# A change to a kernel

A Trainium2 kernel in Tile for eight cores. Each change is traced through the code before it is run; then its result is given, and at the end why.

## The inputs

From the reference program:

~~~python
kernel_name = 'mk_seq_postln_d1_jaxref_r8_f17f9a'
~~~

The reference program's inputs, by name, type and shape, before any split over the cores:

~~~text
L0_attn_x: bfloat16 [1, 1024, 512]
L0_attn_wq: bfloat16 [512, 4096]
L0_attn_wk: bfloat16 [512, 1024]
L0_attn_wv: bfloat16 [512, 1024]
L0_attn_wo: bfloat16 [4096, 512]
L0_ffn_ln_w: bfloat16 [512]
L0_ffn_gate_w: bfloat16 [1792, 512]
L0_ffn_up_w: bfloat16 [1792, 512]
L0_ffn_down_w: bfloat16 [512, 1792]
~~~

## The kernel

This version passes the check below.

~~~python
import numpy as np
import ml_dtypes
import concourse.bass as bass
from concourse import mybir
BF = mybir.dt.bfloat16
F32 = mybir.dt.float32
ALU = mybir.AluOpType
ACTF = mybir.ActivationFunctionType
ET = mybir.EngineType
T, HID, HD, NH = 1024, 512, 128, 4
GROUPS = [list(range(8))]
IT = 112
RMS_EPS = 1e-5
LN_EPS = 1e-5
SCALE = float(1.0 / np.sqrt(HD))
RL_LO, RL_HI = float(np.exp(-60.0)), float(np.exp(40.0))
T0 = (5, 0)
NT = (3, 5)
M = (48, 80)
def input_shard_spec():
    c = ("core_a", "core_b", "hbm")
    return {
        "L0_attn_wq": (None, c),
        "L0_attn_wk": (None, c),
        "L0_attn_wv": (None, c),
        "L0_attn_wo": (c, None),
        "L0_ffn_ln_w": (c,),
        "L0_ffn_gate_w": (None, c),
        "L0_ffn_up_w": (None, c),
        "L0_ffn_down_w": (None, c),
    }
def _rope_tables():
    THETA, FACTOR, HI_FF, LO_FF, ORIG_MAX = (500000.0, 8.0, 4.0, 1.0, 1024)
    inv = 1.0 / THETA ** (np.arange(0, HD, 2, dtype=np.float64) / HD)
    wavelen = 2.0 * np.pi / inv
    low_wl = ORIG_MAX / LO_FF
    high_wl = ORIG_MAX / HI_FF
    smooth = (ORIG_MAX / wavelen - LO_FF) / (HI_FF - LO_FF)
    scaled = np.where(wavelen > low_wl, inv / FACTOR, inv)
    mid = (wavelen <= low_wl) & (wavelen >= high_wl)
    scaled = np.where(mid, (1 - smooth) * inv / FACTOR + smooth * inv, scaled)
    inv = scaled.astype(np.float32)
    pos = np.arange(T, dtype=np.float32)
    fr = pos[:, None] * inv[None, :]
    emb = np.concatenate([fr, fr], axis=-1)
    return np.cos(emb).T.copy(), np.sin(emb).T.copy()
def _sel():
    sel = np.zeros((128, 5, 80), np.float32)
    for p in range(128):
        for t in range(5):
            sel[p, t, 16 * t + p % 16] = 1.0
    return sel.reshape(128, 400).astype(ml_dtypes.bfloat16)
def kernel(tc, ins, outs):
    nc = tc.nc
    out = outs[0]
    x = ins["L0_attn_x"]
    cos_np, sin_np = _rope_tables()
    sin_np[64:128] *= -1.0
    tab = nc.inline_tensor(
        np.concatenate([cos_np, sin_np], axis=1).astype(ml_dtypes.bfloat16), name="ropetab"
    )
    cst = nc.inline_tensor(_sel(), name="constmats")
    with (
        tc.sbuf_pool(name="w", bufs=1) as wp,
        tc.sbuf_pool(name="pt", bufs=4) as pp,
        tc.sbuf_pool(name="tmp", bufs=2) as tp,
        tc.psum_pool(name="ps_s", bufs=2) as ps_s,
        tc.psum_pool(name="ps_o", bufs=2) as ps_o,
        tc.psum_pool(name="ps_m", bufs=2) as ps_m,
    ):
        warm = wp.tile([128, 512], BF, name="warm")
        nc.vector.memset(warm[:], 0.0)
        warm2 = wp.tile([128, 1], BF, name="warm2")
        ident_t = wp.tile([128, 128], BF, name="ident")
        ident = ident_t[:]
        mask_t = wp.tile([128, 128], BF, name="mask")
        mask = mask_t[:]
        sel = wp.tile([128, 5, 80], BF, name="sel")
        x_sb = wp.tile([128, 8, HID], BF, name="x_sb")
        wq = wp.tile([128, 4, 512], BF, name="wq")
        wk = wp.tile([128, 4, 128], BF, name="wk")
        wv = wp.tile([128, 4, 128], BF, name="wv")
        wo = wp.tile([128, 4, 512], BF, name="wo")
        tabs = wp.tile([128, 2, T], BF, name="tabs")
        gw = wp.tile([128, 7, 128], BF, name="gw")
        uw = wp.tile([128, 7, 128], BF, name="uw")
        dw = wp.tile([128, 4, 2 * IT], BF, name="dw")
        dwp = wp.tile([128, 4, 14, 16], BF, name="dwp")
        lnw = wp.tile([128, 1], BF, name="lnw")
        xres = [wp.tile([M[c], HID], BF, name=f"xres{c}") for c in range(2)]
        nc.gpsimd.memset(ident, 1.0)
        nc.gpsimd.affine_select(
            ident, ident, pattern=[[1, 128]], compare_op=ALU.is_equal, fill=0.0, base=0, channel_multiplier=-1
        )
        nc.gpsimd.memset(mask, 1.0)
        nc.gpsimd.affine_select(
            mask, mask, pattern=[[1, 128]], compare_op=ALU.is_ge, fill=0.0, base=0, channel_multiplier=-1
        )
        slab = wp.tile([128, 2, 7, 128], BF, name="slab")
        wall = wp.tile([128, 8, 1792], BF, name="wall")
        dslab = wp.tile([IT, 1024], BF, name="dslab")
        dwall = wp.tile([128, 7, 1024], BF, name="dwall")
        pieces = (((0, 1), (2,)), ((0, 1, 2, 3, 4),))
        send = [[wp.tile([128, len(p), HID], BF, name=f"send{c}{i}") for i, p in enumerate(pieces[c])] for c in (0, 1)]
        recv = [[wp.tile([128, len(p), HID], BF, name=f"recv{c}{i}") for i, p in enumerate(pieces[c])] for c in (0, 1)]
        RW = (HID, HID + 16)
        res = [wp.tile([M[c], RW[c]], BF, name=f"res{c}") for c in range(2)]
        gat = [wp.tile([M[c], 8, RW[c]], BF, name=f"gat{c}") for c in range(2)]
        rls = wp.tile([128, NH, 8], F32, name="rls")
        bad = wp.tile([128, 32], F32, name="bad")
        badc = wp.tile([128, 1], BF, name="badc")
        ones = wp.tile([128, 80], BF, name="ones")
        flag_f = wp.tile([1, 1], F32, name="flag_f")
        flag = wp.tile([1, 1], mybir.dt.int32, name="flag")
        nc.gpsimd.memset(ones[:], 1.0)
        nc.gpsimd.memset(res[1][:, HID:], 0.0)
        mhalf = wp.tile([80, 1], F32, name="mhalf")
        nc.gpsimd.memset(mhalf[:], -0.5)
        lnwc = wp.tile([128, 1], F32, name="lnwc")
        v1 = wp.tile([128, 8, 129], BF, name="v1")
        nc.gpsimd.memset(v1[:, :, 128:129], 1.0)
        xT = wp.tile([128, 4, T], BF, name="xT")
        kq = wp.tile([128, 1 + NH, T], BF, name="kq")
        aT = [wp.tile([128, NH, 128 * NT[c]], BF, name=f"aT{c}") for c in range(2)]
        shared = [wall[:], dwall[:], gat[0][:], gat[1][:]] + [r[:] for rc in recv for r in rc]
        cx = {}
        with (
            tc.collective(replica_groups=GROUPS, shared_outs=shared, sems=6) as cc,
            tc.manual_schedule(engines={ET.PE, ET.SP, ET.Activation}),
        ):
            cx["cc"], cx["sems"] = cc, cc.sems
            xv = x[0].rearrange("(t p) h -> p t h", p=128)
            tabv = tab[:, :].rearrange("p (c t) -> p c t", c=2)
            def load_x(eng, t, n=1):
                eng.dma_start(out=x_sb[:, t : t + n, :], in_=xv[:, t : t + n, :])
            load_x(nc.sync, 0)
            load_x(nc.scalar, 1)
            load_x(nc.sync, 2)
            load_x(nc.scalar, 3)
            nc.sync.dma_start(out=wk[:], in_=ins["L0_attn_wk"].rearrange("(p k) n -> p k n", p=128))
            nc.scalar.dma_start(out=wq[:], in_=ins["L0_attn_wq"].rearrange("(p k) n -> p k n", p=128))
            nc.sync.dma_start(out=tabs[:, :, 0:512], in_=tabv[:, :, 0:512])
            load_x(nc.sync, 4, 2)
            load_x(nc.sync, 6, 2)
            nc.sync.dma_start(out=wv[:], in_=ins["L0_attn_wv"].rearrange("(p k) n -> p k n", p=128))
            nc.sync.dma_start(out=tabs[:, :, 512:1024], in_=tabv[:, :, 512:1024])
            def load_gu():
                for b in range(2):
                    nc.sync.dma_start(
                        out=lnw[64 * b : 64 * b + 64, :], in_=ins["L0_ffn_ln_w"].rearrange("(p o) -> p o", o=1)
                    )
                nc.gpsimd.tensor_scalar_mul(lnwc[:], lnw[:], float((1.0 + RMS_EPS) ** -0.5))
                for wt, key in ((gw, "L0_ffn_gate_w"), (uw, "L0_ffn_up_w")):
                    nc.sync.dma_start(
                        out=wt[:].rearrange("p j c -> p (j c)"),
                        in_=ins[key].rearrange("(p n) h -> p (n h)", p=128),
                    )
            def load_dw():
                nc.sync.dma_start(out=dw[:], in_=ins["L0_ffn_down_w"].rearrange("(k p) n -> p k n", p=128))
                nc.gpsimd.tensor_copy(dwp[:].rearrange("p k n i -> p k i n"), dw[:].rearrange("p k (i n) -> p k i n", n=14))
            def load_rest():
                nc.sync.dma_start(out=wo[:], in_=ins["L0_attn_wo"].rearrange("(k p) n -> p k n", p=128))
                nc.sync.dma_start(out=sel[:], in_=cst[:, :].rearrange("p (t m) -> p t m", t=5))
                pid = nc.sync.partition_id()
                xr = x[0].rearrange("(m r) h -> m r h", r=8)
                for c in (1, 0):
                    nc.sync.dma_start(
                        out=xres[c][:],
                        in_=xr[16 * T0[c] : 16 * T0[c] + M[c], bass.ds(pid, 1), :].rearrange("m r h -> m (r h)"),
                    )
            nc.scalar.activation(warm2[:], warm[:, 0:1], ACTF.Exp)
            pw = ps_m.tile([128, 512], F32, name="psm")
            for _ in range(5):
                nc.tensor.matmul(pw[:], warm[:, 0:128], warm[:], start=True, stop=True)
            st = {}
            def xtr(t):
                pool, name = ((ps_s, "pss"), (ps_m, "psm"), (ps_s, "pss"), (ps_o, "pso"))[t // 2]
                pt = pool.tile([128, 4, 128], BF, name=name)
                for k in range(4):
                    nc.tensor.transpose(pt[:, k, :], x_sb[:, t, k : HID : 4], ident)
                if t in (0, 2, 3):
                    nc.vector.tensor_copy(xT[:, :, bass.ts(t, 128)], pt[:])
                else:
                    nc.scalar.copy(xT[:, :, bass.ts(t, 128)], pt[:])
            def proj_rope(i, half, psum, pool_t1=False):
                pool, name = psum
                raw = tp.tile([128, 2, 512], BF, name="raw")
                t1 = tp.tile([128, 2, 512], BF, name="t1")
                t2 = tp.tile([128, 2, 512], BF, name="t2")
                for b in range(2):
                    ii, hf = (i + b, half) if half is not None else (i, b)
                    ps = pool.tile([128, 512], F32, name=name)
                    for k in range(4):
                        w = wk[:, k, :] if ii == 0 else wq[:, k, 128 * ii - 128 : 128 * ii]
                        nc.tensor.matmul(ps[:], w, xT[:, k, bass.ts(hf, 512)], start=k == 0, stop=k == 3)
                    cos, sin = (tabs[:, a, bass.ts(hf, 512)] for a in range(2))
                    nc.scalar.copy(raw[:, b], ps[:])
                    (nc.gpsimd if pool_t1 else nc.vector).tensor_mul(t1[:, b], raw[:, b], cos)
                    nc.vector.tensor_mul(t2[0:64, b], raw[64:128, b], sin[64:128])
                    nc.vector.tensor_mul(t2[64:128, b], raw[0:64, b], sin[0:64])
                    nc.vector.tensor_add(kq[:, ii, bass.ts(hf, 512)], t1[:, b], t2[:, b])
            def vproj(g):
                pv = ps_m.tile([128, 4, 128], F32, name="psm")
                for t in range(4):
                    for k in range(4):
                        nc.tensor.matmul(
                            pv[:, t, :], xT[:, k, bass.ts(4 * g + t, 128)], wv[:, k, :], start=k == 0, stop=k == 3
                        )
                nc.scalar.copy(v1[:, 4 * g : 4 * g + 4, 0:128], pv[:])
            def slab_gu(wi, wt):
                pt = ps_m.tile([128, 7, 128], BF, name="psm")
                for j in range(7):
                    nc.tensor.transpose(pt[:, j, :], wt[:, j, :], ident)
                nc.vector.tensor_scalar(slab[:, wi], pt[:], lnwc[:], None, op0=ALU.mult)
            def slab_d():
                pt = ps_s.tile([IT, 2, 512], BF, name="pss")
                for a in range(2):
                    for k in range(4):
                        nc.tensor.transpose(
                            pt[:, a, bass.ts(k, 128)],
                            dwp[:, k, 7 * a : 7 * a + 7, :].rearrange("p n i -> p (n i)"), ident,
                        )
                nc.vector.tensor_copy(dslab[:], pt[:].rearrange("p a b -> p (a b)"))
            def gather_w():
                cc, sems = cx["cc"], cx["sems"]
                inc = cc.remote_dma_broadcast_einops(
                    wall[:], slab[:].rearrange("p w j c -> p (w j c)").rearrange_multi_partition("(n i) c -> n i c", i=16),
                    remote_sem=sems[0], repeat="R n i c -> S (R i) n c",
                )
                inc += cc.remote_dma_broadcast_einops(
                    dwall[:], dslab[:].rearrange_multi_partition("(n i) c -> n i c", i=16), remote_sem=sems[0],
                    repeat="R n i c -> S (R i) n c",
                )
                cc.wait_inc(sems[0], inc, acquire=[wall[:], dwall[:]])
            PLAN = {
                1: (
                    ([(0, 0, 0, 0, 4), (1, 0, 1, 1, 3)], (0, 4, 2)),
                    (
                        [(0, 0, 2, 2, 2), (0, 2, 3, 3, 1), (0, 3, 0, 4, 1)]
                        + [(1, 0, 4, 4, 1), (1, 1, 1, 4, 1), (1, 2, 2, 4, 1), (1, 3, 3, 4, 1)],
                        (0, 2, 3),
                    ),
                ),
                0: (
                    ([(0, 0, 0, 5, 3), (1, 0, 1, 5, 3)], None),
                    ([(0, 0, 2, 5, 3), (1, 0, 3, 5, 3)], None),
                    ([(0, 0, 4, 5, 3), (1, 0, 5, 5, 3)], (3, 1, 1)),
                    ([(0, 0, 6, 6, 2), (0, 2, 7, 7, 1)], (0, 2, 2)),
                ),
            }
            def s_group(c, h, g):
                if g == 0:
                    st[c, h] = dict(P=pp.tile([128, 2816], BF, name="P"), at={}, tot=0)
                d = st[c, h]
                blocks, diag = PLAN[c][g]
                ps = ps_s.tile([128, 2, 512], F32, name="pss")
                n0 = sum(b[4] for b in blocks if b[0] == 0)
                n1 = sum(b[4] for b in blocks if b[0] == 1)
                for bank, o, j, t, n in blocks:
                    nc.tensor.matmul(
                        ps[:, bank, 128 * o : 128 * (o + n)], kq[:, 0, bass.ts(j, 128)],
                        kq[:, 1 + h, 128 * t : 128 * (t + n)], start=True, stop=True,
                    )
                    for i in range(n):
                        d["at"][j, t + i] = d["tot"] + 128 * (n0 * bank + o + i)
                dst = d["P"][:, d["tot"] : d["tot"] + 128 * (n0 + n1)]
                if n0 == n1:
                    dst, src = dst.rearrange("p (b q) -> p b q", b=2), ps[:, :, 0 : 128 * n0]
                else:
                    src = ps[:].rearrange("p a b -> p (a b)")[:, 0 : 128 * (n0 + n1)]
                nc.scalar.activation(dst, src, ACTF.Exp, scale=SCALE)
                if diag:
                    o, step, n = diag
                    o = d["tot"] + 128 * o
                    blk = d["P"][:, o : o + 128 * step * n].rearrange("p (b q) -> p b q", b=n)[:, :, 0:128]
                    nc.vector.tensor_mul(blk, blk, mask.unsqueeze(1).to_broadcast([128, n, 128]))
                d["tot"] += 128 * (n0 + n1)
            def av(c, h, ts):
                d = st[c, h]
                if "an" not in d:
                    d["an"] = pp.tile([128, 5, 128], BF, name="an")
                n, t0 = len(ts), ts[0]
                po = ps_o.tile([128, 3, 129], F32, name="pso")
                for i, ti in enumerate(ts):
                    t = T0[c] + ti
                    for j in range(t + 1):
                        o = d["at"][j, t]
                        nc.tensor.matmul(po[:, i, :], d["P"][:, o : o + 128], v1[:, j, :], start=j == 0, stop=j == t)
                rl = rls[:, h, T0[c] + t0 : T0[c] + t0 + n]
                nc.vector.reciprocal(rl, po[:, 0:n, 128])
                nc.vector.tensor_mul(
                    d["an"][:, t0 : t0 + n, :], po[:, 0:n, 0:128], rl.unsqueeze(2).to_broadcast([128, n, 128])
                )
            def tr(c, h, ts, psum=(ps_m, "psm")):
                pt = psum[0].tile([128, 5, 128], BF, name=psum[1])
                n = len(ts)
                for i, t in enumerate(ts):
                    nc.tensor.transpose(pt[:, i, :], st[c, h]["an"][:, t, :], ident)
                nc.vector.tensor_copy(
                    aT[c][:, h, 128 * ts[0] : 128 * (ts[0] + n)], pt[:, 0:n, :].rearrange("p a b -> p (a b)")
                )
            def oproj(c, t):
                po = ps_m.tile([128, 512], F32, name="psm")
                for h in range(NH):
                    nc.tensor.matmul(
                        po[:], aT[c][:, h, bass.ts(t, 128)], wo[:, h, :], start=h == 0, stop=h == NH - 1
                    )
                i = [t in p for p in pieces[c]].index(True)
                dst = send[c][i][:, t - pieces[c][i][0], :]
                if c == 0 and t == 2:
                    nc.vector.tensor_copy(dst[:, 0:256], po[:, 0:256])
                    nc.scalar.copy(dst[:, 256:512], po[:, 256:512])
                elif t % 2 == 0:
                    nc.vector.tensor_copy(dst, po[:])
                else:
                    nc.scalar.copy(dst, po[:])
                if t == pieces[c][i][-1]:
                    cc, sem = cx["cc"], cx["sems"][1 + (2 if c == 1 else i)]
                    inc = cc.remote_dma_broadcast_einops(
                        recv[c][i][:].rearrange("p t h -> p (t h)"),
                        send[c][i][:].rearrange("p t h -> p (t h)"),
                        remote_sem=sem,
                        rearrange="R (a S) c -> S (R a) c",
                    )
                    cc.wait_inc(sem, inc, acquire=[recv[c][i][:]])
            def ln_stats(halves, m):
                s6 = tp.tile([80, 2, 6], F32, name="s6")
                for i in range(2):
                    nc.vector.bn_stats(s6[0:m, i], halves[i])
                mv = tp.tile([80, 2], F32, name="mv")
                nc.vector.bn_aggr(mv[0:m], s6[0:m])
                return mv
            def ln_scale(mv, m, rms, pool_nb=False):
                rs = tp.tile([80, 1], F32, name=f"rs{rms}")
                eps = LN_EPS * RMS_EPS / (1.0 + RMS_EPS) if rms else LN_EPS
                vv = tp.tile([80, 1], F32, name=f"vv{rms}")
                nc.vector.tensor_scalar_add(vv[0:m], mv[0:m, 1:2], eps)
                nc.gpsimd.tensor_tensor(rs[0:m], vv[0:m], mhalf[0:m], op=ALU.pow)
                nb = tp.tile([80, 1], F32, name=f"nb{rms}")
                if pool_nb:
                    nc.gpsimd.tensor_scalar(nb[0:m], rs[0:m], mv[0:m, 0:1], -1.0, op0=ALU.mult, op1=ALU.mult)
                else:
                    nc.vector.scalar_tensor_tensor(
                        nb[0:m], rs[0:m], -1.0, mv[0:m, 0:1], op0=ALU.mult, op1=ALU.mult
                    )
                return rs, nb
            def ln_apply(dst, halves, mv, rs, nb, m, both, perm=False):
                for i in (1, 0):
                    d, src = dst[:, bass.ts(i, 256)], halves[i]
                    if perm:
                        d = dst.rearrange("m (k r i) -> m r k i", k=4, r=8)[:, 4 * i : 4 * i + 4]
                        src = src.rearrange("m (r k i) -> m r k i", k=4, r=4)
                    if i == 0 and both:
                        nc.vector.tensor_scalar(d, src, mv[0:m, 0:1], rs[0:m], op0=ALU.subtract, op1=ALU.mult)
                    else:
                        nc.scalar.activation(d, src, ACTF.Identity, scale=rs[0:m], bias=nb[0:m])
            fs = [{}, {}]
            def ysum(c):
                m = M[c]
                if c == 1:
                    py_t = ps_m.tile([128, 2, 256], F32, name="psm")
                    halves = [py_t[0:m, i] for i in range(2)]
                else:
                    halves = []
                    for i in range(2):
                        py_t = ps_o.tile([128, 256], F32, name="pso")
                        halves.append(py_t[0:m, :])
                for i in range(2):
                    py, cs = halves[i], bass.ts(i, 256)
                    nc.tensor.matmul(py, ident[0:m, 0:m], xres[c][:, cs], start=True, stop=False)
                    for k, p in enumerate(pieces[c]):
                        for b, t in enumerate(p):
                            nc.tensor.matmul(
                                py, sel[:, t, 0:m], recv[c][k][:, b, cs], start=False, stop=t == NT[c] - 1
                            )
                mv = ln_stats(halves, m)
                fs[c].update(halves=halves, mv=mv, rms=ln_scale(mv, m, 1, c == 1), ln=ln_scale(mv, m, 0, c == 1))
            def apply(c, what):
                m, f = M[c], fs[c]
                t = tp.tile([80, HID], BF, name=what)
                rs, nb = f["rms" if what == "nx" else "ln"]
                ln_apply(t[0:m], f["halves"], f["mv"], rs, nb, m, c == 0 and what == "nx", what == "nx")
                f[what] = t
            def nxtr(c):
                m = M[c]
                pt = ps_s.tile([128, 4, 128], BF, name="pss")
                for k in range(4):
                    nc.tensor.transpose(pt[:, k, 0:m], fs[c]["nx"][0:m, bass.ts(k, 128)], ident[0:m, 0:m])
                nxT = tp.tile([128, 4, 80], BF, name="nxT")
                nc.vector.tensor_copy(nxT[:, :, 0:m], pt[:, :, 0:m])
                fs[c]["nxT"] = nxT
                fs[c]["hT"] = tp.tile([128, 14, 80], BF, name="hT")
            def gateup(c, q):
                m = M[c]
                n = min(4, 14 - 4 * q)
                nxT, hT = fs[c]["nxT"], fs[c]["hT"]
                if c == 1:
                    pg_t = ps_s.tile([128, 2, 512], F32, name="pss")
                else:
                    pool, name = ((ps_s, "pss"), (ps_o, "pso"))[q // 2]
                    pg_t = pool.tile([128, 2, 192], F32, name=name)
                for i in range(n):
                    for w in range(2):
                        for k in range(4):
                            b, o = (4 * q + i) % 2, 896 * w + 128 * ((4 * q + i) // 2)
                            nc.tensor.matmul(
                                pg_t[:, w, i * m : i * m + m], wall[:, 4 * b + k, o : o + 128], nxT[:, k, 0:m],
                                start=k == 0, stop=k == 3,
                            )
                g, u = pg_t[:, 0, 0 : n * m], pg_t[:, 1, 0 : n * m]
                th = tp.tile([128, 320], F32, name="th")
                nc.scalar.activation(th[:, 0 : n * m], g, ACTF.Silu)
                nc.vector.tensor_mul(
                    hT[:, 4 * q : 4 * q + n, 0:m],
                    th[:, 0 : n * m].rearrange("p (a b) -> p a b", a=n),
                    u.rearrange("p (a b) -> p a b", a=n),
                )
            def down(c, q):
                m = M[c]
                if q == 0:
                    pool, name = ((ps_s, "pss"), (ps_m, "psm"))[c]
                    fs[c]["pd"] = pool.tile([128, 4, 128], F32, name=name)
                pd = fs[c]["pd"]
                for i in range(4 * q, min(4 * q + 4, 14)):
                    for hc in range(4):
                        o = 512 * (i // 7) + 128 * hc
                        nc.tensor.matmul(
                            pd[:, hc, 0:m], dwall[:, i % 7, o : o + 128], fs[c]["hT"][:, i, 0:m],
                            start=i == 0 and hc == 0, stop=i == 13 and hc == 3, skip_group_check=True,
                        )
                if q == 3:
                    yT = tp.tile([128, 4, 80], BF, name="yT")
                    nc.vector.tensor_copy(yT[:, :, 0:m], pd[:, :, 0:m])
                    fs[c]["yT"] = yT
            def back(c):
                m = M[c]
                pool, name = ((ps_o, "pso"), (ps_m, "psm"))[c]
                halves = []
                for i in range(2):
                    pf_t = pool.tile([128, 256], F32, name=name)
                    pf = pf_t[0:m, :]
                    halves.append(pf)
                    nc.tensor.matmul(
                        pf, ident[0:m, 0:m], fs[c]["z"][0:m, bass.ts(i, 256)], start=True, stop=False,
                        skip_group_check=True,
                    )
                for i in range(2):
                    for b in range(2):
                        nc.tensor.matmul(
                            halves[i][:, bass.ts(b, 128)], fs[c]["yT"][:, 2 * i + b, 0:m], ident, start=False,
                            stop=b == 1, skip_group_check=True,
                        )
                mv = ln_stats(halves, m)
                ln_apply(res[c][:, 0:HID], halves, mv, *ln_scale(mv, m, 0), m, True)
                cc, sem = cx["cc"], cx["sems"][4 + c]
                inc = cc.remote_dma_broadcast_einops(gat[c][:], res[c][:], remote_sem=sem, repeat="R p c -> S p R c")
                cc.wait_inc(sem, inc, acquire=[gat[c][:]])
                ov = out[0].rearrange("(m r) h -> m r h", r=8)
                nc.sync.dma_start(out=ov[16 * T0[c] : 16 * T0[c] + m], in_=gat[c][:, :, 0:HID])
            def count_bad():
                r = rls[:].rearrange("p a b -> p (a b)")
                nc.vector.tensor_scalar(bad[:], r, RL_LO, None, op0=ALU.is_ge)
                nc.vector.scalar_tensor_tensor(bad[:], r, RL_HI, bad[:], op0=ALU.is_le, op1=ALU.mult)
                nc.vector.tensor_scalar(bad[:], bad[:], -1.0, 1.0, op0=ALU.mult, op1=ALU.add)
                with nc.allow_low_precision("a count: only whether it is zero matters"):
                    nc.vector.tensor_reduce(badc[:], bad[:], op=ALU.add, axis=mybir.AxisListType.X)
                pb = ps_m.tile([80, 1], F32, name="psm")
                nc.tensor.matmul(pb[:], ones[:], badc[:], start=True, stop=True)
                nc.vector.tensor_copy(res[1][:, HID : HID + 1], pb[:])
            def any_bad():
                nc.vector.tensor_reduce(
                    flag_f[:], gat[1][0:1, :, HID : HID + 1], op=ALU.add, axis=mybir.AxisListType.XY
                )
                nc.vector.tensor_scalar(flag_f[:], flag_f[:], 0.5, None, op0=ALU.is_ge)
                nc.vector.tensor_copy(flag[:], flag_f[:])
            def safe_attention(c, h):
                for ti in range(NT[c]):
                    t = T0[c] + ti
                    w = 128 * (t + 1)
                    ps = ps_s.tile([128, 2, 512], F32, name="pss")
                    for b in range((w + 511) // 512):
                        n = min(512, w - 512 * b)
                        nc.tensor.matmul(
                            ps[:, b, 0:n], kq[:, 1 + h, bass.ts(t, 128)], kq[:, 0, 512 * b : 512 * b + n],
                            start=True, stop=True,
                        )
                    sc = tp.tile([128, T], F32, name="sc", bufs=1)
                    nc.scalar.copy(sc[:, 0:w], ps[:].rearrange("p a b -> p (a b)")[:, 0:w])
                    nc.gpsimd.affine_select(
                        sc[:, 128 * t : w], sc[:, 128 * t : w], pattern=[[-1, 128]], compare_op=ALU.is_ge,
                        fill=-3e38, base=0, channel_multiplier=1,
                    )
                    mx = tp.tile([128, 1], F32, name="mx")
                    nc.vector.tensor_reduce(mx[:], sc[:, 0:w], op=ALU.max, axis=mybir.AxisListType.X)
                    nc.vector.tensor_scalar_mul(mx[:], mx[:], -SCALE)
                    P = pp.tile([128, 2816], BF, name="P")
                    l = tp.tile([128, 1], F32, name="l")
                    nc.scalar.activation(
                        P[:, 0:w], sc[:, 0:w], ACTF.Exp, scale=SCALE, bias=mx[:], accum_out=l[:]
                    )
                    nc.vector.reciprocal(l[:], l[:])
                    nc.vector.tensor_scalar_mul(P[:, 0:w], P[:, 0:w], l[:])
                    pt = ps_m.tile([128, T], BF, name="psm")
                    for j in range(t + 1):
                        nc.tensor.transpose(pt[:, bass.ts(j, 128)], P[:, bass.ts(j, 128)], ident)
                    nc.vector.tensor_copy(P[:, 1024 : 1024 + w], pt[:, 0:w])
                    po = ps_o.tile([128, 128], F32, name="pso")
                    for j in range(t + 1):
                        nc.tensor.matmul(
                            po[:], v1[:, j, 0:128], P[:, 1024 + 128 * j : 1152 + 128 * j], start=j == 0, stop=j == t
                        )
                    nc.scalar.copy(aT[c][:, h, bass.ts(ti, 128)], po[:])
            for t in range(4):
                xtr(t)
            O, Mm, S = (ps_o, "pso"), (ps_m, "psm"), (ps_s, "pss")
            proj_rope(0, 0, O)
            proj_rope(2, 0, Mm)
            load_gu()
            load_dw()
            for t in range(4, 8):
                xtr(t)
            vproj(0)
            slab_gu(0, gw)
            s_group(1, 0, 0)
            slab_gu(1, uw)
            load_rest()
            proj_rope(0, 1, O, True)
            slab_d()
            gather_w()
            s_group(1, 1, 0)
            proj_rope(2, 1, Mm, True)
            s_group(1, 2, 0)
            proj_rope(4, None, O, True)
            vproj(1)
            s_group(1, 0, 1)
            av(1, 0, (0, 1))
            s_group(1, 3, 0)
            av(1, 1, (0, 1))
            s_group(1, 1, 1)
            av(1, 2, (0, 1))
            av(1, 0, (2, 3, 4))
            s_group(1, 2, 1)
            av(1, 3, (0, 1))
            av(1, 1, (2, 3, 4))
            tr(1, 0, range(5))
            s_group(1, 3, 1)
            av(1, 2, (2, 3, 4))
            tr(1, 1, range(5))
            s_group(0, 0, 0)
            av(1, 3, (2, 3, 4))
            tr(1, 2, range(5))
            s_group(0, 0, 1)
            s_group(0, 0, 2)
            tr(1, 3, range(5))
            oproj(1, 0)
            s_group(0, 0, 3)
            oproj(1, 1)
            for h in range(NH - 1):
                for g in range(4):
                    s_group(0, h + 1, g)
                    if h == 0 and g < 3:
                        oproj(1, g + 2)
                    if g == 1:
                        if h > 0:
                            tr(0, h - 1, range(3))
                        av(0, h, (0, 1))
                    if h == 2 and g == 0:
                        ysum(1)
                    if g == 3:
                        av(0, h, (2,))
            apply(1, "nx")
            nc.scalar.activation(warm2[:], st[0, 3]["P"][:, 2687:2688], ACTF.Silu)
            apply(1, "z")
            av(0, 3, (0, 1))
            tr(0, 2, range(3))
            av(0, 3, (2,))
            tr(0, 3, (0, 1), S)
            nxtr(1)
            tr(0, 3, (2,), S)
            oproj(0, 0)
            oproj(0, 1)
            oproj(0, 2)
            gateup(1, 0)
            count_bad()
            gateup(1, 1)
            gateup(1, 2)
            ysum(0)
            gateup(1, 3)
            apply(0, "nx")
            apply(0, "z")
            for q in range(4):
                down(1, q)
            nxtr(0)
            back(1)
            gateup(0, 0)
            gateup(0, 1)
            gateup(0, 2)
            gateup(0, 3)
            for q in range(4):
                down(0, q)
            back(0)
            any_bad()
        redo = nc.values_load(flag[:], min_val=0, max_val=1)
        with tc.If(redo != 0):
            with tc.collective(replica_groups=GROUPS, shared_outs=shared[2:], sems=5) as cc:
                cx["cc"], cx["sems"] = cc, [None] + list(cc.sems)
                for c in (1, 0):
                    for h in range(NH):
                        safe_attention(c, h)
                    for t in range(NT[c]):
                        oproj(c, t)
                for c in (1, 0):
                    ysum(c)
                    apply(c, "nx")
                    apply(c, "z")
                    nxtr(c)
                    for q in range(4):
                        gateup(c, q)
                    for q in range(4):
                        down(c, q)
                    back(c)
~~~

## The check

Each version is built for the chip and then run in the instruction-level simulator with its race detector on. The run must end, and the outputs must be finite and agree with the reference within bounds. A version can fail by a data race, a semaphore race, a deadlock, NaN or inf, wrong values, a read of memory that it has not written, or a refusal by the build. The simulator fills memory that was never written with NaN and refuses most reads of bytes that still belong to an earlier tile. Tile gives a tile its slot at its first write; tiles of one tag take their slots in the order in which the code first writes them, while other ready work may be reordered; a deadlock over slots is found when the kernel is built.

## Change 1, to the kernel above

~~~diff
--- before.py
+++ after.py
@@ -108,12 +108,15 @@
         gat = [wp.tile([M[c], 8, RW[c]], BF, name=f"gat{c}") for c in range(2)]
         rls = wp.tile([128, NH, 8], F32, name="rls")
         bad = wp.tile([128, 32], F32, name="bad")
+        after = wp.tile([1, 16], BF, name="after")
         badc = wp.tile([128, 1], BF, name="badc")
         ones = wp.tile([128, 80], BF, name="ones")
         flag_f = wp.tile([1, 1], F32, name="flag_f")
         flag = wp.tile([1, 1], mybir.dt.int32, name="flag")
         nc.gpsimd.memset(ones[:], 1.0)
         nc.gpsimd.memset(res[1][:, HID:], 0.0)
+        eps = wp.tile([80, 1], F32, name="eps")
+        nc.gpsimd.memset(eps[:], LN_EPS)
         mhalf = wp.tile([80, 1], F32, name="mhalf")
         nc.gpsimd.memset(mhalf[:], -0.5)
         lnwc = wp.tile([128, 1], F32, name="lnwc")
@@ -125,7 +128,7 @@
         shared = [wall[:], dwall[:], gat[0][:], gat[1][:]] + [r[:] for rc in recv for r in rc]
         cx = {}
         with (
-            tc.collective(replica_groups=GROUPS, shared_outs=shared, sems=6) as cc,
+            tc.collective(replica_groups=GROUPS, shared_outs=shared, sems=7) as cc,
             tc.manual_schedule(engines={ET.PE, ET.SP, ET.Activation}),
         ):
             cx["cc"], cx["sems"] = cc, cc.sems
@@ -157,7 +160,6 @@
                     )
             def load_dw():
                 nc.sync.dma_start(out=dw[:], in_=ins["L0_ffn_down_w"].rearrange("(k p) n -> p k n", p=128))
-                nc.gpsimd.tensor_copy(dwp[:].rearrange("p k n i -> p k i n"), dw[:].rearrange("p k (i n) -> p k i n", n=14))
             def load_rest():
                 nc.sync.dma_start(out=wo[:], in_=ins["L0_attn_wo"].rearrange("(k p) n -> p k n", p=128))
                 nc.sync.dma_start(out=sel[:], in_=cst[:, :].rearrange("p (t m) -> p t m", t=5))
@@ -190,9 +192,14 @@
                 for b in range(2):
                     ii, hf = (i + b, half) if half is not None else (i, b)
                     ps = pool.tile([128, 512], F32, name=name)
-                    for k in range(4):
-                        w = wk[:, k, :] if ii == 0 else wq[:, k, 128 * ii - 128 : 128 * ii]
-                        nc.tensor.matmul(ps[:], w, xT[:, k, bass.ts(hf, 512)], start=k == 0, stop=k == 3)
+                    n = 256 if (ii, hf) == (0, 0) else 512
+                    for o in range(0, 512, n):
+                        for k in range(4):
+                            w = wk[:, k, :] if ii == 0 else wq[:, k, 128 * ii - 128 : 128 * ii]
+                            nc.tensor.matmul(
+                                ps[:, o : o + n], w, xT[:, k, 512 * hf + o : 512 * hf + o + n],
+                                start=k == 0, stop=k == 3,
+                            )
                     cos, sin = (tabs[:, a, bass.ts(hf, 512)] for a in range(2))
                     nc.scalar.copy(raw[:, b], ps[:])
                     (nc.gpsimd if pool_t1 else nc.vector).tensor_mul(t1[:, b], raw[:, b], cos)
@@ -212,8 +219,12 @@
                 for j in range(7):
                     nc.tensor.transpose(pt[:, j, :], wt[:, j, :], ident)
                 nc.vector.tensor_scalar(slab[:, wi], pt[:], lnwc[:], None, op0=ALU.mult)
+            def permute_d():
+                nc.gpsimd.tensor_copy(
+                    dwp[:].rearrange("p k n i -> p k i n"), dw[:].rearrange("p k (i n) -> p k i n", n=14)
+                )
             def slab_d():
-                pt = ps_s.tile([IT, 2, 512], BF, name="pss")
+                pt = ps_m.tile([IT, 2, 512], BF, name="psm")
                 for a in range(2):
                     for k in range(4):
                         nc.tensor.transpose(
@@ -221,17 +232,13 @@
                             dwp[:, k, 7 * a : 7 * a + 7, :].rearrange("p n i -> p (n i)"), ident,
                         )
                 nc.vector.tensor_copy(dslab[:], pt[:].rearrange("p a b -> p (a b)"))
-            def gather_w():
-                cc, sems = cx["cc"], cx["sems"]
+            def gather(dst, src, sem):
+                cc = cx["cc"]
                 inc = cc.remote_dma_broadcast_einops(
-                    wall[:], slab[:].rearrange("p w j c -> p (w j c)").rearrange_multi_partition("(n i) c -> n i c", i=16),
-                    remote_sem=sems[0], repeat="R n i c -> S (R i) n c",
-                )
-                inc += cc.remote_dma_broadcast_einops(
-                    dwall[:], dslab[:].rearrange_multi_partition("(n i) c -> n i c", i=16), remote_sem=sems[0],
+                    dst, src.rearrange_multi_partition("(n i) c -> n i c", i=16), remote_sem=sem,
                     repeat="R n i c -> S (R i) n c",
                 )
-                cc.wait_inc(sems[0], inc, acquire=[wall[:], dwall[:]])
+                cc.wait_inc(sem, inc, acquire=[dst])
             PLAN = {
                 1: (
                     ([(0, 0, 0, 0, 4), (1, 0, 1, 1, 3)], (0, 4, 2)),
@@ -415,35 +422,47 @@
                     th[:, 0 : n * m].rearrange("p (a b) -> p a b", a=n),
                     u.rearrange("p (a b) -> p a b", a=n),
                 )
-            def down(c, q):
+            def back_z(c):
                 m = M[c]
-                if q == 0:
-                    pool, name = ((ps_s, "pss"), (ps_m, "psm"))[c]
-                    fs[c]["pd"] = pool.tile([128, 4, 128], F32, name=name)
-                pd = fs[c]["pd"]
-                for i in range(4 * q, min(4 * q + 4, 14)):
-                    for hc in range(4):
-                        o = 512 * (i // 7) + 128 * hc
-                        nc.tensor.matmul(
-                            pd[:, hc, 0:m], dwall[:, i % 7, o : o + 128], fs[c]["hT"][:, i, 0:m],
-                            start=i == 0 and hc == 0, stop=i == 13 and hc == 3, skip_group_check=True,
-                        )
-                if q == 3:
-                    yT = tp.tile([128, 4, 80], BF, name="yT")
-                    nc.vector.tensor_copy(yT[:, :, 0:m], pd[:, :, 0:m])
-                    fs[c]["yT"] = yT
-            def back(c):
-                m = M[c]
-                pool, name = ((ps_o, "pso"), (ps_m, "psm"))[c]
-                halves = []
+                fs[c]["out"] = []
                 for i in range(2):
-                    pf_t = pool.tile([128, 256], F32, name=name)
+                    pf_t = ps_m.tile([128, 256], F32, name="psm")
                     pf = pf_t[0:m, :]
-                    halves.append(pf)
+                    fs[c]["out"].append(pf)
                     nc.tensor.matmul(
                         pf, ident[0:m, 0:m], fs[c]["z"][0:m, bass.ts(i, 256)], start=True, stop=False,
                         skip_group_check=True,
                     )
+            def down(c):
+                m = M[c]
+                if c == 1:
+                    pd_t = ps_m.tile([128, 4, 128], F32, name="psm")
+                    pds = [pd_t[:, 0:2], pd_t[:, 2:4]]
+                else:
+                    pds = []
+                    for _ in range(2):
+                        pd_t = ps_s.tile([128, 2, 128], F32, name="pss")
+                        pds.append(pd_t[:])
+                cut = 10 if c == 0 else 0
+                for f, ns in ((0, range(cut)), (1, range(cut)), (0, range(cut, 14)), (1, range(cut, 14))):
+                    for n in ns:
+                        for b in range(2):
+                            o = 512 * (n // 7) + 256 * f + 128 * b
+                            nc.tensor.matmul(
+                                pds[f][:, b, 0:m], dwall[:, n % 7, o : o + 128], fs[c]["hT"][:, n, 0:m],
+                                start=n == 0 and b == 0 and (c == 0 or f == 0), stop=n == 13 and b == 1,
+                                skip_group_check=True,
+                            )
+                yT = tp.tile([128, 4, 80], BF, name="yT")
+                if c == 1:
+                    nc.vector.tensor_copy(yT[:, :, 0:m], pd_t[:, :, 0:m])
+                else:
+                    nc.vector.tensor_copy(yT[:, 0:2, 0:m], pds[0][:, :, 0:m])
+                    nc.scalar.copy(yT[:, 2:4, 0:m], pds[1][:, :, 0:m])
+                fs[c]["yT"] = yT
+            def back(c):
+                m = M[c]
+                halves = fs[c]["out"]
                 for i in range(2):
                     for b in range(2):
                         nc.tensor.matmul(
@@ -451,12 +470,29 @@
                             stop=b == 1, skip_group_check=True,
                         )
                 mv = ln_stats(halves, m)
-                ln_apply(res[c][:, 0:HID], halves, mv, *ln_scale(mv, m, 0), m, True)
+                dst = res[c][:, 0:HID]
+                if c == 1:
+                    rs, nb = ln_scale(mv, m, 0, True)
+                    for i in range(2):
+                        nc.vector.tensor_scalar(
+                            dst[:, bass.ts(i, 256)], halves[i], mv[0:m, 0:1], rs[0:m], op0=ALU.subtract, op1=ALU.mult
+                        )
+                else:
+                    rs = tp.tile([80, 1], F32, name="rs0")
+                    nc.scalar.activation(rs[0:m], mv[0:m, 1:2], ACTF.Sqrt, bias=eps[0:m])
+                    nc.vector.reciprocal(rs[0:m], rs[0:m])
+                    nb = tp.tile([80, 1], F32, name="nb0")
+                    nc.vector.scalar_tensor_tensor(
+                        nb[0:m], rs[0:m], -1.0, mv[0:m, 0:1], op0=ALU.mult, op1=ALU.mult
+                    )
+                    ln_apply(dst, halves, mv, rs, nb, m, True)
                 cc, sem = cx["cc"], cx["sems"][4 + c]
                 inc = cc.remote_dma_broadcast_einops(gat[c][:], res[c][:], remote_sem=sem, repeat="R p c -> S p R c")
                 cc.wait_inc(sem, inc, acquire=[gat[c][:]])
+            def store(c, a=0, b=None):
+                b = b or M[c]
                 ov = out[0].rearrange("(m r) h -> m r h", r=8)
-                nc.sync.dma_start(out=ov[16 * T0[c] : 16 * T0[c] + m], in_=gat[c][:, :, 0:HID])
+                nc.sync.dma_start(out=ov[16 * T0[c] + a : 16 * T0[c] + b], in_=gat[c][a:b, :, 0:HID])
             def count_bad():
                 r = rls[:].rearrange("p a b -> p (a b)")
                 nc.vector.tensor_scalar(bad[:], r, RL_LO, None, op0=ALU.is_ge)
@@ -525,8 +561,7 @@
             slab_gu(1, uw)
             load_rest()
             proj_rope(0, 1, O, True)
-            slab_d()
-            gather_w()
+            gather(wall[:], slab[:].rearrange("p w j c -> p (w j c)"), cx["sems"][0])
             s_group(1, 1, 0)
             proj_rope(2, 1, Mm, True)
             s_group(1, 2, 0)
@@ -534,6 +569,7 @@
             vproj(1)
             s_group(1, 0, 1)
             av(1, 0, (0, 1))
+            permute_d()
             s_group(1, 3, 0)
             av(1, 1, (0, 1))
             s_group(1, 1, 1)
@@ -550,6 +586,8 @@
             av(1, 3, (2, 3, 4))
             tr(1, 2, range(5))
             s_group(0, 0, 1)
+            slab_d()
+            gather(dwall[:], dslab[:], cx["sems"][6])
             s_group(0, 0, 2)
             tr(1, 3, range(5))
             oproj(1, 0)
@@ -588,17 +626,20 @@
             gateup(1, 3)
             apply(0, "nx")
             apply(0, "z")
+            down(1)
+            nxtr(0)
+            back_z(1)
+            back(1)
+            store(1, 0, 40)
             for q in range(4):
-                down(1, q)
-            nxtr(0)
-            back(1)
-            gateup(0, 0)
-            gateup(0, 1)
-            gateup(0, 2)
-            gateup(0, 3)
-            for q in range(4):
-                down(0, q)
+                gateup(0, q)
+            nc.scalar.activation(warm2[:], warm[:, 0:1], ACTF.Sqrt)
+            back_z(0)
+            down(0)
             back(0)
+            nc.sync.dma_start(out=after[:], in_=res[0][0:1, 0:16])
+            store(1, 40)
+            store(0)
             any_bad()
         redo = nc.values_load(flag[:], min_val=0, max_val=1)
         with tc.If(redo != 0):
@@ -616,6 +657,7 @@
                     nxtr(c)
                     for q in range(4):
                         gateup(c, q)
-                    for q in range(4):
-                        down(c, q)
+                    down(c)
+                    back_z(c)
                     back(c)
+                    store(c)
~~~

### Trace

**1. Hunks in order.**
- New `after` [1,16] BF and `eps` [80,1] F32 in `wp`; a Pool memset of `eps`.
- `sems=6` becomes 7.
- The permute copy into `dwp` leaves `load_dw` for `permute_d`.
- `proj_rope` splits its matmuls into two 256-column groups when `(ii, hf) == (0, 0)`.
- `slab_d` moves from tag `pss` to `psm`.
- `gather_w` becomes `gather(dst, src, sem)`, on `sems[0]` for `wall` and `sems[6]` for `dwall`.
- `back` loses its identity matmuls to `back_z` (tag `psm` for both c); `down(c)` is one call: one `psm` tile for c=1, two `pss` tiles for c=0.
- `back` normalises c=1 on VectorE, and c=0 through `Sqrt` and reciprocal; stores become `store(c, a, b)`.
- Call order: `permute_d`, `slab_d` and `gather(dwall)` come later; the tail and the redo branch use the new functions.

**2. Does the split in `proj_rope` lose a partial sum?** `ps` is [128,512] F32, 2048 bytes, one bank. For o=0, k runs 0..3, with start at k=0 and stop at k=3. For o=256, k=0 starts again and clears the bits of the whole bank. The Trainium skill's PSUM page says such a start clears bits, not data, and the o=0 group is already complete. Columns 0..255 keep their sums, and `nc.scalar.copy(raw[:, b], ps[:])` reads all 512. Slices `512 * hf + o` with hf=0 are 0:256 and 256:512 of `xT`. Values are unchanged.

**3. Who writes `dwp` before `slab_d`?** `permute_d()` stands after `av(1, 0, (0, 1))`, and `slab_d()` after `s_group(0, 0, 1)`, later in the text. `dw` was loaded in `load_dw`. Tile therefore sees write before read. PE waits there on Pool; Pool's earlier `pool_t1` products depend on `proj_rope` and its send in `gather(wall)` on `slab_gu`, both of which PE has already issued. No cycle.

**4. Does `psm` hold the moved tile?** [112,2,512] BF is 2048 bytes per partition, one bank. Each of the eight transposes takes [128,112] and writes 112 partitions by 128 columns of BF, dense and even. Budget: `pss` 2×2 banks, `pso` 2×1 (512·4 = 2048 bytes), `psm` 2×1, 8 in all as before. Order of `psm` there: `tr(1,2)`, `slab_d`, `tr(1,3)`, `oproj(1,0)`; each is released by a copy that needs only its own PE work.

**5. Gathers and semaphores.** `slab` as p (w j c) is 128×1792, n=8, matching `wall` [128,8,1792]; `dslab` is 112×1024, n=7, matching `dwall` [128,7,1024]. Indices in use: 0 and 6 for gathers, 1, 2, 3 for `oproj`, 4 and 5 for `back`. Seven semaphores cover 0..6, one exchange each, so no wait can be met by another exchange's increments. `wait_inc(sem, inc, acquire=[dst])` still acquires both buffers, `dwall` long before `down(1)`. The redo list `[None] + 5` gives 1..5, and the redo calls no `gather`. The engine on which `wait_inc` sits is not printed, but every core sends before it waits, in the same order.

**6. `down(1)`: does the second half lack a start?** `pd_t` is one bank, `cut` = 0, so the first two ranges are empty. f=0, n=0, b=0: start, bits cleared on all four quadrants (128 output partitions). f=0, b=1, n=0: bits clear, overwrite. n=1..13 accumulate. Then f=1, n=0: start is `c == 0 or f == 0`, False; those columns were never written since the clear, so they overwrite. A True start here would also have been harmless to f=0's data. `stop` at f=0, n=13 has no effect on hardware by the PSUM page, and `skip_group_check=True` is set. Offsets: `256 * f + 128 * b` is the old `128 * hc` with hc = 2f+b; n=13 gives `dwall[:, 6, 512+...]`, last column 1024.

**7. `down(0)`.** Two `pss` tiles, each 1024 bytes in its own two-bank slot. Order: f0 n0..9, f1 n0..9, f0 n10..13, f1 n10..13. Each tile has its own start at n=0, b=0, so neither clears the other. VectorE reading `pds[0]` while PE still writes `pds[1]` is on a different bank. `yT` 0:2 and 2:4 are both written before `back` reads them. `cut` = 10 needs `hT` from q=0..2, all issued.

**8. Can the new slot order stall?** `psm`: `pb` of `count_bad`, `pd_t`, two tiles of `back_z(1)`, two of `back_z(0)`. The second tile of `back_z(1)` needs `pd_t` freed by the `yT` copy, which needs only `down(1)`, already issued. `back_z(0)` needs the c=1 halves freed by `ln_stats` and the two `tensor_scalar`s, which follow `back(1)`'s matmuls, earlier on PE. `pss`: `nxtr(0)`, `gateup(0,0)`, `gateup(0,1)`, then the two `down(0)` tiles, freed by Silu and the product. `pso` no longer serves `back(0)`; `gateup(0,2)` waits for `apply(0,"z")`, earlier on ScalarE. All waits point backward.

**9. `back` arithmetic and operands.** `fs[c]["out"]` is set by `back_z` before `back` in both paths, and `fs[c]["z"]` by `apply`. c=1: (x − mean)·rs on VectorE with one PSUM input, legal. c=0: `Sqrt` with `bias=eps[0:m]`, where `eps` is filled with 1e-5; reciprocal gives the same as pow −0.5, within the skill's modest sqrt error. The name `eps` inside `ln_scale` is local, so the tile is not overwritten. Tags `rs0` and `nb0` keep shape [80,1] F32. The warm-up `Sqrt` reads `warm`, which is zero, and gives 0.

**10. Stores.** T0[1]=0: rows 0..39 from `gat[1][0:40]`, then 40..79; T0[0]=5: rows 80..127 from `gat[0][0:48]`. Disjoint, complete. `store(1, 0, 40)` follows `back(1)`'s `wait_inc`. The `after` DMA reads 32 bytes of `res[0]`, written by `back(0)`, into a tile nobody reads; it only delays SP until local data exist. `any_bad` reads `gat[1]` alone.

**11. Redo branch.** `down`, `back_z`, `back`, `store` in order; `wall` and `dwall` are still resident. f=1's dependence on f=0's start holds as both write the one bank of the same tile `pd_t` and f=0 comes first in program order. SBUF growth is two tiny tiles.

**12. Weighing.** No fault followed to an end. The riskiest new access is f=1's unstarted accumulation in the shared bank of `down(1)`; it is closed by `start=n == 0 and b == 0 and (c == 0 or f == 0)` coming first with the whole bank cleared. The remaining doubt is the unseen placement of `wait_inc`. The forecast is a pass.

Verdict before the run: it passes the check (chance of passing: 88 in 100).

### Result

The version passed the check.

## Why change 1 passed

A near version deadlocked:

~~~text
concourse.bass_interp.DeadlockException: Deadlock detected!
Tile psm_2568 (needed by I-2569, InstMatmult from kernel.py::451) is waiting for a slot of tag 'psm' (without tag= or offset=, a tile's tag is its name) of pool 'ps_m' (bufs=2); all of that tag's slots are held by psm_2564, psm_2566.
If the tiles on a line above must be live at the same time, raise bufs= for their tag or give some of them another tag.
Core 0, ins I-2570, InstMatmult from kernel.py::451 deadlocked waiting for instruction I-2569, InstMatmult from kernel.py::451 to start in instruction I-2570
[cut]
~~~

From that version to this one:

~~~diff
--- before.py
+++ after.py
@@ -634,5 +634,5 @@
             for q in range(4):
                 gateup(0, q)
-            nc.scalar.activation(warm2[:], fs[0]["hT"][:, 13, 0:1], ACTF.Sqrt)
+            nc.scalar.activation(warm2[:], warm[:, 0:1], ACTF.Sqrt)
             back_z(0)
             down(0)
@@ -658,6 +658,6 @@
                     for q in range(4):
                         gateup(c, q)
+                    down(c)
                     back_z(c)
-                    down(c)
                     back(c)
                     store(c)
~~~

The place that could most easily have broken is the redo branch's order on tag `psm`, which has `bufs=2`. `back_z(c)` takes two `psm` tiles. They stay live until `back` has added `yT` to them and normalised them, and `yT` comes from `down`. For c=1, `down` itself takes a `psm` tile, `pd_t`.

The near version called `back_z(c)` before `down(c)`. In the branch's first pass, c=1, the third tile needed a slot that only `back(1)` could free, and `back(1)` needed `down(1)`. The message says so: `psm_2568` waits while all slots are held by `psm_2564, psm_2566`. It names no functions, but counted from the hunk headers its `kernel.py::451` is the matmul in `down`, so `psm_2568` is `pd_t` and the two holders are the `back_z` tiles. The other line that differs, the operand of the warm-up `Sqrt`, takes no `psm` tile.

In this version `down(c)` stands before `back_z(c)`. `pd_t` is released by the `yT` copy, which needs only `down`'s matmuls, so `back_z` gets both slots. The main path has `down(1)` before `back_z(1)`. It may put `back_z(0)` before `down(0)`, because `down(0)` draws from `pss`. The rule, tiles of one tag are first written in code order and wait for a free slot, comes from the stated check; the message shows the wait for a slot.

On a chip. No chip run of this version is shown, and a pass in the simulator leaves that open.

The trace in hindsight. The forecast was right. Step 8 decided it for the main path: it follows `pd_t` and the four `back_z` tiles through the two `psm` slots. Step 11 recites the redo order, "`down`, `back_z`, `back`, `store` in order", without testing it against `psm`, though reversing the first two is what deadlocked. Step 12 therefore named a lesser risk, the unstarted accumulation, which step 6 closes correctly.

The doubt in steps 5 and 12 over the unprinted engine of `wait_inc` is settled: by default it executes nothing and holds no engine, and later accesses to the acquired buffers wait for the count.

To carry over. When a change splits a function so that one part holds every slot of a PSUM tag until a later part finishes, check in each call path, fallback branches included, that nothing called between them needs a tile of that tag.
